# A change to a kernel

A Trainium2 kernel in Tile for eight cores. Each change is traced through the code before it is run; then its result is given, and at the end why.

## The inputs

From the reference program:

~~~python
kernel_name = 'mk_adj_resnorm_d4_adj_r2_ce3f48'
~~~

The reference program's inputs, by name, type and shape, before any split over the cores:

~~~text
x: bfloat16 [5120, 64]
adj: bfloat16 [5120, 5120]
L0_gnn_W_u: bfloat16 [64, 64]
L0_gnn_diag_u: bfloat16 [2048]
L0_gnn_par_u: bfloat16 [2]
L0_gnn_W_i: bfloat16 [64, 64]
L0_gnn_diag_i: bfloat16 [3072]
L0_gnn_par_i: bfloat16 [2]
L0_gnn_ln_gamma: bfloat16 [64]
L0_gnn_ln_beta: bfloat16 [64]
L2_gnn_W: bfloat16 [128, 64]
L2_gnn_b: bfloat16 [64]
L3_gnn_weight: bfloat16 [4, 64, 64]
L3_gnn_bias: bfloat16 [64]
~~~

## The kernel

This version passes the check below.

~~~python
from contextlib import ExitStack
import numpy as np
import ml_dtypes
import concourse.bass as bass
import concourse.tile as tile
from concourse import mybir
from concourse.masks import make_identity
BF = mybir.dt.bfloat16
F32 = mybir.dt.float32
ALU = mybir.AluOpType
ACTF = mybir.ActivationFunctionType
AX = mybir.AxisListType
ENG = mybir.EngineType
P = 128
NR = 8
MC = 5
F = 64
NPAN = 5
GROUPS = [list(range(8))]
LN_EPS = 1e-5
def input_shard_spec():
    c8 = ("core_a", "core_b", "hbm")
    return {"x": (c8, None), "adj": (c8, None)}
def _select_table():
    t = np.zeros((8, 40, 10), np.float32)
    for c in range(8):
        for m in range(5):
            q = c * 5 + m
            t[c, q, m if q < 16 else 5 + m] = 1.0
    return t.astype(ml_dtypes.bfloat16)
HOP = 0.13
PEHOP = 0.2
GATE = (15, 19)
LOADED = 22.8
ARRIVE = 4.25
NEXT = 0.795
HB = {0: (0, 0), 1: (1, 0), 2: (1, 1), 3: (2, 0), 4: (3, 0)}
HN = {0: 1, 1: 2, 2: 1, 3: 1}
class Order:
    def __init__(self, rings):
        self.free = {"pe": 0.0, "dve": 0.0, "act": 0.0, "pool": 0.0}
        self.done = {}
        self.waiting = {}
        self.ready = []
        self.count = 0
        self.rings = {tag: (n, []) for tag, n in rings.items()}
        self.wire = 0.0
    def add(self, key, eng, fn, deps=(), prio=0.0, at=0.0, slot=None, rel=None):
        deps = [d if isinstance(d, tuple) and len(d) == 2 and isinstance(d[1], float) else (d, None) for d in deps]
        t = dict(key=key, eng=eng, fn=fn, prio=(prio, self.count), at=at, slot=slot, rel=rel, left=0)
        self.count += 1
        for d, lat in deps:
            if d in self.done:
                self._arrive(t, d, lat)
            else:
                t["left"] += 1
                self.waiting.setdefault(d, []).append((t, lat))
        if not t["left"]:
            self.ready.append(t)
    def _arrive(self, t, d, lat):
        when, src = self.done[d]
        if lat is None:
            lat = 0.0 if src == "net" else PEHOP if "pe" in (src, t["eng"][0][0]) and not src == t["eng"][0][0] else HOP
            if src == "pe" and t["eng"][0][0] == "pe":
                lat = 0.0
        t["at"] = max(t["at"], when + lat)
    def _finish(self, key, when, src):
        self.done[key] = (when, src)
        for t, lat in self.waiting.pop(key, ()):
            self._arrive(t, key, lat)
            t["left"] -= 1
            if not t["left"]:
                self.ready.append(t)
    def run(self):
        while self.ready:
            cands = {}
            for t in self.ready:
                at = t["at"]
                if t["slot"]:
                    n, ring = self.rings[t["slot"]]
                    if len(ring) >= n:
                        if ring[-n] not in self.done:
                            continue
                        at = max(at, self.done[ring[-n]][0] + PEHOP)
                for e, dur in t["eng"]:
                    cands.setdefault(e, []).append((max(at, self.free[e]), t["prio"], dur, e, t))
            best = None
            for e, cs in cands.items():
                c = min(cs, key=lambda c: c[:2])
                if e == "pool":
                    c = min((d for d in cs if d[0] <= c[0] + 0.2), key=lambda c: (c[1], c[0]))
                if e in ("dve", "act"):
                    c = min((d for d in cs if d[0] <= c[0] + 0.3 * c[2]), key=lambda c: (c[1], c[0]))
                if best is None or c[:3] < best[:3]:
                    best = c
            start, _, dur, e, t = best
            if e == "pe":
                if start - self.free["pe"] > 0.3:
                    self.idle(int((16 if start < 9 else 15) * (start - self.free["pe"])))
            self.ready.remove(t)
            if t["slot"]:
                self.rings[t["slot"]][1].append(t["rel"])
            if len(t["eng"]) > 1:
                t["fn"](e)
            else:
                t["fn"]()
            self.free[e] = start + dur
            if e == "pool":
                go = max(start + 0.38, self.wire, min(LOADED, start + 4.2))
                self.wire = go + 0.364
                self._finish(t["key"], self.wire + 0.32, "net")
            else:
                self._finish(t["key"], start + dur, e)
        assert not self.waiting, list(self.waiting)[:5]
def kernel(tc, ins, outs):
    nc = tc.nc
    x, adj, out = ins["x"], ins["adj"], outs[0]
    table = nc.inline_tensor(_select_table(), name="chunk_select")
    with (
        tc.sbuf_pool(name="big", bufs=1) as big,
        tc.sbuf_pool(name="const", bufs=1) as cst,
        ExitStack() as late_pools,
        tc.manual_schedule(engines={ENG.PE, ENG.DVE, ENG.Activation, ENG.Pool, ENG.SP}),
    ):
        V, S, T = nc.vector, nc.scalar, nc.tensor
        early_pools = ExitStack()
        pacc = early_pools.enter_context(tc.psum_pool(name="pacc", bufs=1))
        ptr = early_pools.enter_context(tc.psum_pool(name="ptr", bufs=1))
        pz = early_pools.enter_context(tc.psum_pool(name="pz", bufs=1))
        pools = {}
        rings = {"tr": 3, "z": 1, "q": 3}
        turns = dict.fromkeys(rings, 0)
        def turn(tag, shape, dt, name):
            turns[tag] += 1
            pool = ptr if tag == "tr" else pz if tag == "z" else late("q")
            return pool.tile(shape, dt, name=name, tag=f"{tag}{turns[tag] % rings[tag]}")
        def late(which):
            if not pools:
                early_pools.close()
                pools["q"] = late_pools.enter_context(tc.psum_pool(name="psmall", bufs=1, reuse_waits="tile"))
                pools["acc"] = late_pools.enter_context(tc.psum_pool(name="pstage", bufs=1, reuse_waits="tile"))
            return pools[which]
        def sb(name, shape, dt=F32):
            return cst.tile(shape, dt, name=name)
        ident = sb("ident", [P, P], BF)
        make_identity(nc, ident[:])
        warm = sb("warm", [P, P], BF)
        V.memset(warm[:], 0.0)
        xb = sb("xb", [P, MC, F], BF)
        nc.sync.dma_start(out=xb[:], in_=x[:, :].rearrange("(m p) f -> p m f", p=P))
        wui = sb("wui", [F, 2, F], BF)
        d40 = sb("d40", [40, P], BF)
        par = sb("par", [P, 4], BF)
        nc.sync.dma_start(out=wui[:, 0, :], in_=ins["L0_gnn_W_u"][:, :])
        nc.gpsimd.dma_start(out=wui[:, 1, :], in_=ins["L0_gnn_W_i"][:, :])
        nc.gpsimd.dma_start(out=d40[0:16, :], in_=ins["L0_gnn_diag_u"][:].rearrange("(q p) -> q p", p=P))
        nc.gpsimd.dma_start(out=d40[16:40, :], in_=ins["L0_gnn_diag_i"][:].rearrange("(q p) -> q p", p=P))
        pid = S.partition_id()
        sel = sb("sel", [40, 10], BF)
        S.dma_start(out=sel[:], in_=table[bass.ds(pid, 1), :, :].rearrange("a q m -> (a q) m"))
        S.preload_act_table(ACTF.Sqrt)
        anat = {}
        gam = sb("gam", [P, F + 1], BF)
        vecs = sb("vecs", [P, 3, F], BF)
        for p in range(NPAN):
            for m in range(MC):
                t = big.tile([P, 1024], BF, name=f"an{p}_{m}")
                nc.sync.dma_start(out=t[:], in_=adj[m * P:(m + 1) * P, p * 1024:(p + 1) * 1024])
                anat[p, m] = t
                if (p, m) == (0, 0):
                    nc.sync.dma_start(out=par[:, 0:2], in_=ins["L0_gnn_par_u"][:].partition_broadcast(P))
                    nc.sync.dma_start(out=par[:, 2:4], in_=ins["L0_gnn_par_i"][:].partition_broadcast(P))
            if p == 1:
                nc.sync.dma_start(out=gam[:, 0:F], in_=ins["L0_gnn_ln_gamma"][:].partition_broadcast(P))
                nc.sync.dma_start(out=vecs[:, 0, :], in_=ins["L0_gnn_ln_beta"][:].partition_broadcast(P))
        V.memset(gam[:, F:F + 1], 1.0)
        bet, b2v, b3v = (vecs[:, i, :] for i in range(3))
        w2 = sb("w2", [P, 2, F], BF)
        w3r = sb("w3r", [F, 4, F], BF)
        def late_loads(after):
            for dst, src in (
                (b2v, ins["L2_gnn_b"][:].partition_broadcast(P)),
                (b3v, ins["L3_gnn_bias"][:].partition_broadcast(P)),
                (w2[0:F, 0, :], ins["L2_gnn_W"][64:128, :]),
                (w2[0:F, 1, :], ins["L2_gnn_W"][0:64, :]),
                (w3r[:], ins["L3_gnn_weight"][:, :, :].rearrange("k i o -> i k o")),
            ):
                load = nc.sync.dma_start(out=dst, in_=src)
                tc.add_manual_dep(load.ins, after.ins.name, mybir.DependencyInfo(mybir.DependencyClass.Sync, mybir.DependencyReason.DATA), reason="late load")
        epsc, onec = sb("epsc", [P, 1]), sb("onec", [P, 1])
        V.memset(epsc[:], LN_EPS)
        V.memset(onec[:], 1.0)
        cpad, u3, cw3 = sb("cpad", [P, MC, P], BF), sb("upad", [P, MC, P], BF), sb("cw3", [P, 4, F], BF)
        V.memset(cpad[:, :, F:P], 0.0)
        V.memset(u3[:, :, F:P], 0.0)
        V.memset(w2[F:P, :, :], 0.0)
        V.memset(cw3[F:P, :, :], 0.0)
        cenp, w3 = sb("cenp", [P, P], BF), sb("w3", [P, 4, F], BF)
        V.memset(cenp[:], 0.0)
        V.memset(w3[F:P, :, :], 0.0)
        zg = [sb(f"zg{p}", [P, NR, 80], BF) for p in range(NPAN)]
        for t in zg:
            V.memset(t[:, :, 64:65], 1.0)
        zr = [sb(f"zr{p}", [P, NR, F], BF) for p in range(NPAN)]
        rw = sb("rw", [F, 3, F], BF)
        V.tensor_scalar(rw[:, 0, :], ident[0:64, 0:64], -1.0 / 64, None, ALU.add)
        V.tensor_copy(out=cenp[0:F, 0:F], in_=rw[:, 0, :])
        STAGES = ("x1", "y", "b3", "b2", "b1")
        ev = {(s, m): sb(f"ev_{s}{m}", [P, NR, F], BF) for s in STAGES for m in range(MC)}
        ev.update({("o", m): sb(f"ev_o{m}", [P, NR * F], BF) for m in range(MC)})
        parts = [('z',), ('x1', 'y'), ('b3', 'b2'), ('b1', 'o')]
        outs_of = lambda s: [t[:] for t in zr + zg] if s == "z" else [ev[s, m][:] for m in range(MC)]
        with ExitStack() as opened:
            now = {}
            def collective(s):
                part = next(p for p in parts if s in p)
                if now.get("part") != part:
                    opened.close()
                    shared = [t for q in part for t in outs_of(q)]
                    cc = opened.enter_context(tc.collective(replica_groups=GROUPS, shared_outs=shared, sems=len(shared)))
                    now.update(part=part, cc=cc, sems=list(cc.sems))
                return now["cc"]
            collective("z")
            od = Order(rings)
            def broadcast(stage, dst, src, **pattern):
                cc = collective(stage)
                s = now["sems"].pop(0)
                inc = cc.remote_dma_broadcast_einops(dst, src, remote_sem=s, **pattern)
                cc.wait_inc(s, inc, acquire=[dst])
            def gather(key, dst, src, dep, prio):
                od.add(key, [("pool", 0.06)], lambda: broadcast("z" if key[0] == "zg" else key[1], dst, src, repeat="R p f -> S p R f"), [dep], prio)
            def vec(key, dur, fn, deps, prio, at=0.0):
                od.add(key, [("dve", dur)], fn, deps, prio, at)
            def act(key, dur, fn, deps, prio, at=0.0):
                od.add(key, [("act", dur)], fn, deps, prio, at)
            wps = turn("tr", [P, F], F32, "wps")
            for _ in range(40):
                T.matmul(wps[:], lhsT=warm[:], rhs=warm[:, 0:F], start=True, stop=True)
            od.free["pe"] = 2.5
            od.free["act"] = 3.5
            wm, pp, dsc = sb("wm", [F, 2]), sb("pp", [P, 2]), sb("dsc", [P, 2, MC])
            xt, e, et = sb("xt", [F, MC, P], BF), sb("e", [P, MC, F], BF), sb("et", [P, MC, F])
            ps = {}
            def emit_xt():
                ps["xt"] = turn("z", [F, MC, P], BF, "xtp")
                for m in range(MC):
                    T.transpose(ps["xt"][:, m, :], xb[:, m, :], ident[:])
            def emit_d():
                ps["d"] = turn("tr", [P, 10], F32, "dps")
                T.matmul(ps["d"][:], lhsT=d40[:], rhs=sel[:], start=True, stop=True)
            def emit_ep(i):
                ms = range(2 * i, min(2 * i + 2, MC))
                def f():
                    if i:
                        t = h_bank(1 + i)[:, 0:len(ms) * 3 * F].rearrange("p (m k f) -> p m k f", m=len(ms), k=3)
                    else:
                        t = turn("z", [P, 2, 3, F], F32, "ep0")
                    for j, m in enumerate(ms):
                        ps["e", m] = t[:, j, :, :]
                        T.matmul(t[:, j, :, :], lhsT=xt[:, m, :], rhs=rw[:], start=(j == 0), stop=(j == len(ms) - 1), skip_group_check=True)
                return f
            od.add("xtT", [("pe", 0.4)], emit_xt, prio=-5, at=2.5, slot="z", rel="xt")
            vec("xt", 0.4, lambda: V.tensor_copy(out=xt[:], in_=ps["xt"][:]), ["xtT"], -6)
            vec("wm", 0.14, lambda: V.tensor_reduce(wm[:], wui[:], AX.X, ALU.add), [], -5, at=3.0)
            vec("wc", 0.2, lambda: V.scalar_tensor_tensor(rw[:, 1:3, :], wm[:].unsqueeze(2).broadcast_to((F, 2, F)), -1.0 / 64, wui[:], ALU.mult, ALU.add), ["wm"], -5)
            vec("pp", 0.07, lambda: V.tensor_tensor(pp[:], par[:, 0:4:2], par[:, 1:4:2], ALU.mult), [], -5, at=3.85)
            for i in range(3):
                last = ("e", min(2 * i + 1, MC - 1))
                od.add(("ep", i), [("pe", 0.2)], emit_ep(i), ["xt", "wc"] + ["d"] * (i > 0), -5, slot=None if i else "z", rel=last)
            ex = sb("ex", [P, MC, F])
            for m in range(MC):
                act(("ex", m), 0.2, lambda m=m: S.copy(out=ex[:, m, :], in_=ps["e", m][:, 0, :]), [("ep", m // 2)], -5)
            od.add("d", [("pe", 0.06)], emit_d, [("ep", 0)], -4.5, at=3.9, slot="tr", rel="dsc1")
            for k in range(2):
                vec(f"dsc{k}", 0.13, lambda k=k: V.tensor_scalar(dsc[:, k, :], ps["d"][:, 5 * k:5 * k + 5], pp[:, k:k + 1], None, ALU.mult), ["d", "pp"], -5)
            for m in range(MC):
                vec(("et", m), 0.2, lambda m=m: V.scalar_tensor_tensor(et[:, m, :], ps["e", m][:, 1, :], dsc[:, 0, m:m + 1], ex[:, m, :], ALU.mult, ALU.add), ["dsc1", ("ex", m)], -4)
                vec(("e", m), 0.2, lambda m=m: V.scalar_tensor_tensor(e[:, m, :], ps["e", m][:, 2, :], dsc[:, 1, m:m + 1], et[:, m, :], ALU.mult, ALU.add), [("et", m)], -4)
            at, acc, seen = {}, {}, {}
            def flags(key, n):
                seen[key] = seen.get(key, 0) + 1
                return dict(start=seen[key] == 1, stop=seen[key] == n, skip_group_check=True)
            def h_bank(b):
                if b not in acc:
                    acc[b] = pacc.tile([P, 512], F32, name=f"acc_h{b}")
                return acc[b]
            def h_acc(o):
                b, j = HB[o]
                return b, h_bank(b)[:, j * 65:j * 65 + 65]
            def accumulator(s, o):
                if (s, o) not in acc:
                    acc[s, o] = late("acc").tile([P, F], F32, name=f"acc_{s}{o}", tag=f"acc{o}")
                return acc[s, o]
            def emit_t(p, m):
                def f():
                    tp = ps["T", p, m] = turn("tr", [P, 8, P], BF, f"tp{p}_{m}")
                    for b in range(8):
                        T.transpose(tp[:, b, :], anat[p, m][:, b * P:(b + 1) * P], ident[:])
                return f
            def emit_at(p, m):
                def f(eng):
                    t = at[p, m] = big.tile([P, 8, P], BF, name=f"at{p}_{m}")
                    if eng == "dve":
                        V.tensor_copy(out=t[:], in_=ps["T", p, m][:])
                    else:
                        S.copy(out=t[:], in_=ps["T", p, m][:])
                return f
            def emit_z(p, m):
                def f():
                    if ("z", p) not in ps:
                        ps["z", p] = turn("z", [P, NR, F], F32, f"zt{p}")
                    for b in range(8):
                        T.matmul(ps["z", p][:, b, :], lhsT=anat[p, m][:, b * P:(b + 1) * P], rhs=e[:, m, :], **flags(("z", p), 40))
                return f
            def emit_h(p, o, half):
                def f():
                    bank, a = h_acc(o)
                    for b in range(4 * half, 4 * half + 4):
                        T.matmul(a, lhsT=at[p, o][:, b, :], rhs=zg[p][:, b, 0:65], **flags(("h", bank), 40 * HN[bank]))
                return f
            zp, zm, gate = {}, {}, sb("gate", [1, 1], BF)
            for p in range(NPAN):
                for m in range(MC):
                    i = p * MC + m
                    arr = ARRIVE + NEXT * i + 0.2 * (i > 9)
                    od.add(("T", p, m), [("pe", 0.53)], emit_t(p, m), [("ep", 2)], prio=i + 0.5, at=arr, slot="tr", rel=("at", p, m))
                    od.add(("at", p, m), [("dve", 0.6), ("act", 0.9)], emit_at(p, m), [("T", p, m)], prio=i)
                    od.add(("z", p, m), [("pe", 0.265)], emit_z(p, m), [("e", m)], prio=i - 20, at=arr,
                           slot="z" if m == 0 else None, rel=("zp", p))
                    for half in range(2):
                        od.add(("h", p, m, half), [("pe", 0.1325)], emit_h(p, m, half), [("at", p, m), ("zg", p)], prio=100 + m * NPAN + p)
                zp[p], zm[p] = sb(f"zp{p}", [P, NR, F], BF), sb(f"zm{p}", [P, F], BF)
                zdone = [("z", p, m) for m in range(MC)]
                def emit_zp(eng, p=p):
                    (V.tensor_copy if eng == "dve" else S.copy)(out=zp[p][:], in_=ps["z", p][:])
                def emit_zr(p=p):
                    if p < 2:
                        nc.gpsimd.tensor_copy(out=gate[:], in_=anat[GATE[p] // MC, GATE[p] % MC][0:1, 0:1])
                    broadcast("z", zr[p][:], zp[p][:], rearrange="R p S f -> S p R f")
                od.add(("zp", p), [("act", 0.5), ("dve", 0.6)], emit_zp, zdone, -3)
                od.add(("zr", p), [("pool", 0.06)], emit_zr, [("zp", p)], prio=-50, at=ARRIVE + NEXT * (22 if p == 3 else GATE[min(p, 1)]))
                def reduce(p=p):
                    with nc.allow_low_precision("bf16 exchange operand"):
                        r = V.tensor_reduce(zm[p][:], zr[p][:].rearrange("p r f -> p f r"), AX.X, ALU.add)
                    if p == NPAN - 1:
                        late_loads(r)
                vec(("zm", p), 0.62, reduce, [("zr", p)], -3)
                gather(("zg", p), zg[p][:, :, 0:64], zm[p][:], ("zm", p), 0)
            xb2 = sb("xb2", [P, MC, F])
            bm, betc, b3c = sb("bm", [P, 2]), sb("betc", [P, F]), sb("b3c", [P, F])
            def emit_cp():
                ps["cp"] = turn("q", [P, 4, F], F32, "cp")
                T.matmul(ps["cp"][:], lhsT=cenp[:], rhs=w3[:], start=True, stop=True)
            for i, (n, src, dst, at0, dep) in enumerate((("bet", bet, betc, 14.5, []), ("b3", b3v, b3c, 0.0, [(("zm", NPAN - 1), 4.0)]))):
                vec(n + "m", 0.14, lambda i=i, src=src: V.tensor_reduce(bm[:, i:i + 1], src, AX.X, ALU.add), dep, 90 + 200 * i, at=at0)
                vec(n + "c", 0.14, lambda i=i, src=src, dst=dst: V.scalar_tensor_tensor(dst[:], bm[:, i:i + 1].broadcast_to((P, F)), -1.0 / 64, src, ALU.mult, ALU.add), [n + "m"], 90 + 200 * i)
            vec("xb2", 0.4, lambda: V.scalar_tensor_tensor(xb2[:], ex[:], 2.0, betc[:].unsqueeze(1).broadcast_to((P, MC, F)), ALU.mult, ALU.add), ["betc"], 90)
            act("w3a", 0.2, lambda: S.copy(out=w3[0:F, 0, :], in_=w3r[:, 3, :]), [(("zm", NPAN - 1), 4.0)], 290)
            act("w3b", 0.2, lambda: S.copy(out=w3[0:F, 1, :], in_=w3r[:, 2, :]), [(("zm", NPAN - 1), 4.0)], 290)
            act("w3c", 0.2, lambda: S.copy(out=w3[0:F, 3, :], in_=w3r[:, 0, :]), [(("zm", NPAN - 1), 4.0)], 290)
            vec("w3d", 0.14, lambda: V.tensor_tensor(w3[0:F, 2, :], w3r[:, 1, :], w3r[:, 3, :], ALU.subtract), [(("zm", NPAN - 1), 4.0)], 290)
            wm3 = sb("wm3", [F, 4])
            od.add("cp", [("pe", 0.14)], emit_cp, ["w3a", "w3b", "w3c", "w3d", ("g", "x1", 3)], 200, slot="q", rel="cw3")
            vec("cwm", 0.33, lambda: V.tensor_reduce(wm3[:], ps["cp"][0:F], AX.X, ALU.add), ["cp"], 300)
            vec("cw3", 0.33, lambda: V.scalar_tensor_tensor(cw3[0:F, :, :], wm3[:].unsqueeze(2).broadcast_to((F, 4, F)), -1.0 / 64, ps["cp"][0:F], ALU.mult, ALU.add), ["cwm"], 300)
            rdeg, xs = sb("rdeg", [P, MC]), sb("xs", [P, MC])
            tdeg = sb("tdeg", [P, MC, F + 1])
            x1, x1p, x2, xa = sb("x1", [P, MC, F], BF), sb("x1p", [P, MC, F]), sb("x2", [P, MC, F]), sb("xa", [P, MC, F])
            xw, fin = sb("xw", [P, MC, 3, F]), sb("fin", [P, MC, F])
            finb = sb("finb", [P, MC, F], BF)
            def stats(key, o, u, dep, pr, eps=epsc[:], deps=[]):
                st, mv, sd = sb(f"{key}st{o}", [P, 6]), sb(f"{key}mv{o}", [P, 2]), sb(f"{key}sd{o}", [P, 1])
                vec((key + "st", o), 0.135, lambda: V.bn_stats(st[:], u), [dep], pr)
                vec((key + "mv", o), 0.075, lambda: V.bn_aggr(mv[:], st[:]), [(key + "st", o)], pr)
                act((key + "sd", o), 0.19, lambda: S.activation(sd[:], mv[:, 1:2], ACTF.Sqrt, bias=eps), [(key + "mv", o)] + deps, pr)
                vec((key + "rs", o), 0.075, lambda: V.reciprocal(sd[:], sd[:]), [(key + "sd", o)], pr)
                return mv[:, 0:1], sd[:]
            def through(key, o, srct, dep, rhs, width, pr, deps=[]):
                t = sb(f"{key}t{o}", [P, P], BF)
                def tr():
                    ps[key, "T", o] = turn("q", [P, P], BF, f"{key}tp{o}")
                    T.transpose(ps[key, "T", o][:], srct, ident[:])
                def cpy(eng):
                    (V.tensor_copy if eng == "dve" else S.copy)(out=t[:], in_=ps[key, "T", o][:])
                def mm():
                    ps[key, o] = turn("q", [P, width // F, F], F32, f"{key}p{o}")
                    T.matmul(ps[key, o][:], lhsT=t[:], rhs=rhs[:], start=True, stop=True)
                od.add((key + "T", o), [("pe", 0.07)], tr, [dep], pr, slot="q", rel=(key + "c", o))
                od.add((key + "c", o), [("act", 0.18), ("dve", 0.14)], cpy, [(key + "T", o)], pr)
                od.add((key + "mm", o), [("pe", width / 1950)], mm, [(key + "c", o)] + deps, pr, slot="q", rel=(key + "rel", o))
            def units_done(s, o):
                return [("h", p, m, i) for p in range(NPAN) for m in range(MC) for i in range(2) if HB[m][0] == HB[o][0]] if s == "h" else [(s, o, k, i) for k in range(MC) for i in range(2)]
            def epi0(o, pr):
                a = lambda: h_acc(o)[1]
                sq, var, sd, t, u = sb(f"sq{o}", [P, F]), sb(f"var{o}", [P, 1]), sb(f"sd0{o}", [P, 1]), tdeg[:, o, :], sb(f"u{o}", [P, F])
                act(("sq", o), 0.2, lambda: S.activation(sq[:], a()[:, 0:64], ACTF.Square, scale=0.125, accum_out=var[:]), units_done("h", o), pr)
                vec(("t", o), 0.135, lambda: V.tensor_tensor(t, a(), gam[:], ALU.mult), [("sq", m) for m in range(MC) if HB[m][0] == HB[o][0]], pr)
                act(("sd0", o), 0.19, lambda: S.activation(sd[:], var[:], ACTF.Sqrt, bias=epsc[:]), [("sq", o)], pr)
                en = sb(f"en0{o}", [P, 1])
                vec(("u0", o), 0.196, lambda: V.scalar_tensor_tensor(u[:], xb2[:, o, :], sd[:], t[:, 0:F], ALU.mult, ALU.add), [("sd0", o), ("t", o), "xb2"], pr)
                act(("en0", o), 0.094, lambda: S.activation(en[:], sd[:], ACTF.Square, scale=LN_EPS ** 0.5), [("sd0", o)], pr + 1)
                mean, rs = stats("l0", o, u[:], ("u0", o), pr, en[:], [("en0", o)])
                vec(("x1", o), 0.223, lambda: V.tensor_scalar(x1[:, o, :], u[:], mean, rs, ALU.subtract, ALU.mult), [("l0rs", o)], pr)
                gather(("g", "x1", o), ev["x1", o][:], x1[:, o, :], ("x1", o), pr)
                act(("x1p", o), 0.33, lambda: S.activation(x1p[:, o, :], x1[:, o, :], ACTF.Identity, scale=0.9, bias=onec[:], accum_out=xs[:, o:o + 1]), [("x1", o)], pr + 60)
            yos = [sb(f"yo{o}", [P, F], BF) for o in range(MC)]
            def epi1(o, pr):
                a = lambda: acc["x1", o]
                j, os, mu, c = sb(f"j1{o}", [P, F]), sb(f"os{o}", [P, 1]), sb(f"mu{o}", [P, 1]), cpad[:, o, 0:F]
                vec(("os", o), 0.135, lambda: V.scalar_tensor_tensor(j[:], a()[:], -0.01, x1[:, o, :], ALU.mult, ALU.mult, accum_out=os[:]), units_done("x1", o), pr)
                vec(("mu", o), 0.075, lambda: V.scalar_tensor_tensor(mu[:], xs[:, o:o + 1], 1.0 / 64, os[:], ALU.mult, ALU.add), [("os", o), ("x1p", o)], pr)
                vec(("c", o), 0.223, lambda: V.tensor_scalar(c, x1p[:, o, :], os[:], mu[:], ALU.add, ALU.subtract), [("mu", o)], pr)
                j2, ssq, rs = sb(f"j1s{o}", [P, F]), sb(f"ssq{o}", [P, 1]), sb(f"l1rs{o}", [P, 1])
                through("y", o, cpad[:, o, :], ("c", o), w2, 128, pr)
                act(("l1sq", o), 0.24, lambda: S.activation(j2[:], c, ACTF.Square, scale=0.125, accum_out=ssq[:]), [("c", o)], pr + 1)
                act(("l1sd", o), 0.19, lambda: S.activation(rs[:], ssq[:], ACTF.Sqrt, bias=epsc[:]), [("l1sq", o)], pr + 1)
                vec(("l1rs", o), 0.075, lambda: V.reciprocal(rs[:], rs[:]), [("l1sd", o)], pr)
                yp = lambda k: ps["y", o][:, k, :]
                yo = yos[o]
                vec(("yo", o), 0.192, lambda: V.tensor_scalar(yo[:], yp(0), rs[:], None, ALU.mult), [("ymm", o), ("l1rs", o)], pr)
                gather(("g", "y", o), ev["y", o][:], yo[:], ("yo", o), pr)
                vec(("yrel", o), 0.196, lambda: V.scalar_tensor_tensor(xa[:, o, :], yp(1), rs[:], b2v, ALU.mult, ALU.add), [("yo", o)], pr + 5)
                act(("x2", o), 0.2, lambda: S.activation(x2[:, o, :], c, ACTF.Copy, scale=rs[:]), [("l1rs", o), ("c", o)], pr + 60)
            def epi2(o, pr):
                a = lambda: acc["y", o]
                zz, r, j, ss, bo = sb(f"zz{o}", [P, F]), sb(f"r{o}", [P, F]), sb(f"j2{o}", [P, F]), sb(f"ss{o}", [P, 1]), sb(f"bo3{o}", [P, F], BF)
                vec(("zz", o), 0.196, lambda: V.scalar_tensor_tensor(zz[:], a()[:], rdeg[:, o:o + 1], xa[:, o, :], ALU.mult, ALU.add), units_done("y", o) + [("yrel", o), "rdeg"], pr)
                vec(("ss", o), 0.135, lambda: V.scalar_tensor_tensor(j[:], zz[:], 0.0, zz[:], ALU.max, ALU.mult, accum_out=ss[:]), [("zz", o)], pr)
                act(("r", o), 0.147, lambda: S.activation(r[:], zz[:], ACTF.Relu), [("zz", o)], pr)
                act(("nr", o), 0.094, lambda: S.activation(ss[:], ss[:], ACTF.Sqrt), [("ss", o)], pr)
                vec(("nm", o), 0.07, lambda: V.tensor_scalar(ss[:], ss[:], 1e-12, None, ALU.max), [("nr", o)], pr)
                en = sb(f"en{o}", [P, 1])
                vec(("u3", o), 0.196, lambda: V.scalar_tensor_tensor(u3[:, o, 0:F], x2[:, o, :], ss[:], r[:], ALU.mult, ALU.add), [("nm", o), ("r", o), ("x2", o)], pr)
                act(("en", o), 0.1, lambda: S.activation(en[:], ss[:], ACTF.Square, scale=LN_EPS ** 0.5), [("nm", o)], pr + 1)
                mean, rs = stats("l2", o, u3[:, o, 0:F], ("u3", o), pr + 1, en[:], [("en", o)])
                through("b", o, u3[:, o, :], ("u3", o), cw3, 256, pr, ["cw3"])
                vec(("bo3", o), 0.192, lambda: V.tensor_scalar(bo[:], ps["b", o][:, 0, :], rs, None, ALU.mult), [("bmm", o), ("l2rs", o)], pr)
                gather(("g", "b3", o), ev["b3", o][:], bo[:], ("bo3", o), pr)
                act(("brel", o), 0.304, lambda: S.activation(xw[:, o, :, :], ps["b", o][:, 1:4, :], ACTF.Copy, scale=rs), [("bo3", o)], pr + 5)
                vec(("f0", o), 0.223, lambda: V.tensor_scalar(fin[:, o, :], u3[:, o, 0:F], mean, rs, ALU.subtract, ALU.mult), [("l2rs", o), ("bo3", MC - 1)], pr + 150)
                vec(("f1", o), 0.135, lambda: V.tensor_tensor(fin[:, o, :], fin[:, o, :], xw[:, o, 2, :], ALU.add), [("f0", o), ("brel", o)], pr + 150)
                vec(("f2", o), 0.135, lambda: V.tensor_tensor(fin[:, o, :], fin[:, o, :], b3c[:], ALU.add), [("f1", o)], pr + 150)
            def epi34(s, nxt, o, pr):
                bo = sb(f"bo_{s}{o}", [P, F], BF)
                k = 0 if s == "b3" else 1
                vec((s, "bo", o), 0.196, lambda: V.scalar_tensor_tensor(bo[:], acc[s, o][:], 2.0, xw[:, o, k, :], ALU.mult, ALU.add), units_done(s, o) + [("brel", o)], pr)
                gather(("g", nxt, o), ev[nxt, o][:], bo[:], (s, "bo", o), pr)
                if s == "b3":
                    vec(("fin", o), 0.135, lambda: V.tensor_tensor(finb[:, o, :], fin[:, o, :], bo[:], ALU.subtract), [("f2", o), (s, "bo", o)], pr + 150)
            def epi5(o, pr):
                a, ob, sq, rs = lambda: acc["b1", o][:], sb(f"ob{o}", [P, F], BF), sb(f"sq5{o}", [P, F]), sb(f"rs5{o}", [P, 1])
                act(("sq5", o), 0.24, lambda: S.activation(sq[:], a(), ACTF.Square, scale=0.125, accum_out=rs[:]), units_done("b1", o), pr)
                act(("sd5", o), 0.19, lambda: S.activation(rs[:], rs[:], ACTF.Sqrt, bias=epsc[:]), [("sq5", o)], pr)
                vec(("rs5", o), 0.075, lambda: V.reciprocal(rs[:], rs[:]), [("sd5", o)], pr)
                vec(("ob", o), 0.192, lambda: V.tensor_scalar(ob[:], a(), rs[:], None, ALU.mult), [("rs5", o)], pr)
                def fin_out():
                    g = ev["o", o]
                    broadcast("o", g[:], ob[:], repeat="R (a b) f -> S (R a) (b f)", sizes=dict(b=8))
                    for m, eng in {2: (), 3: (), 4: ((3, S), (2, S), (4, nc.sync))}.get(o, ((o, nc.sync),)):
                        eng.dma_start(out=out[:, :].rearrange("(r m a b) f -> m r a (b f)", m=MC, a=16, b=8)[m], in_=ev["o", m][:])
                od.add(("g", "o", o), [("pool", 0.06)], fin_out, [("ob", o)], pr)
            def unit(s, o, k, half):
                def f():
                    a = accumulator(s, o)
                    if s == "b1" and k == MC - 1 and half:
                        T.matmul(a[:], lhsT=ident[:], rhs=finb[:, o, :], **flags((s, o), 41))
                    for r in range(4 * half, 4 * half + 4):
                        kc = r * MC + k
                        T.matmul(a[:], lhsT=at[kc // 8, o][:, kc % 8, :], rhs=ev[s, k][:, r, :], **flags((s, o), 41 if s in ("y", "b1") else 40))
                    if s == "y" and k == o and half:
                        T.matmul(a[:], lhsT=ident[:], rhs=yos[o][:], **flags((s, o), 41))
                return f
            for o in range(MC):
                epi0(o, 100 + o)
            vec("rd0", 0.07, lambda: V.tensor_scalar(rdeg[:], tdeg[:, :, F], 1.0, 1.0, ALU.add, ALU.max), [("x1", m) for m in range(MC)], 160)
            vec("rdeg", 0.08, lambda: V.reciprocal(rdeg[:], rdeg[:]), ["rd0"], 160)
            reads = {"x1": lambda o: [((n, m), -10.0) for n in ("t", "sq") for m in range(MC)], "y": lambda o: [("os", o)], "b3": lambda o: [("zz", o)],
                     "b2": lambda o: [("b3", "bo", o)], "b1": lambda o: [("b2", "bo", o)]}
            for i, s in enumerate(STAGES):
                base = 200 * (i + 1)
                for o in range(MC):
                    for k in range(MC):
                        prio = base + 5 * o + k
                        for half in range(2):
                            od.add((s, o, k, half), [("pe", 0.1325)], unit(s, o, k, half), [("g", s, k)] + [("at", p, o) for p in range(NPAN)] + reads[s](o) + [("fin", o)] * (s == "b1" and k == MC - 1), prio)
                    pr = base - 50 + o
                    if s == "x1":
                        epi1(o, pr)
                    elif s == "y":
                        epi2(o, pr)
                    elif s == "b1":
                        epi5(o, pr)
                    else:
                        epi34(s, STAGES[i + 1], o, pr)
            def idle(n):
                if pools:
                    s = max((i for i, s in enumerate(STAGES) if ("g", s, 0) in od.done or (STAGES[max(i - 1, 0)], 0, MC - 1, 1) in od.done), default=0)
                    s = STAGES[s]
                    if (s, 0) in seen or s == "x1" or not all(d in od.done for d in reads[s](0)):
                        return
                    t = accumulator(s, 0)
                elif ("h", 0) in seen:
                    return
                else:
                    t = h_acc(0)[1]
                for _ in range(n):
                    T.matmul(t[:, 0:F], lhsT=warm[:], rhs=warm[:, 0:F], start=True, stop=True)
            od.idle = idle
            od.run()
~~~

## The check

Each version is built for the chip and then run in the instruction-level simulator with its race detector on. The run must end, and the outputs must be finite and agree with the reference within bounds. A version can fail by a data race, a semaphore race, a deadlock, NaN or inf, wrong values, a read of memory that it has not written, or a refusal by the build. The simulator fills memory that was never written with NaN and refuses most reads of bytes that still belong to an earlier tile. Tile gives a tile its slot at its first write; tiles of one tag take their slots in the order in which the code first writes them, while other ready work may be reordered; a deadlock over slots is found when the kernel is built.

## Change 1, to the kernel above

~~~diff
--- before.py
+++ after.py
@@ -31,8 +31,8 @@
 HOP = 0.13
 PEHOP = 0.2
 GATE = (15, 19)
-LOADED = 22.8
-ARRIVE = 4.25
+LOADED = 21.9
+ARRIVE = 3.3
 NEXT = 0.795
 HB = {0: (0, 0), 1: (1, 0), 2: (1, 1), 3: (2, 0), 4: (3, 0)}
 HN = {0: 1, 1: 2, 2: 1, 3: 1}
@@ -151,10 +151,11 @@
         wui = sb("wui", [F, 2, F], BF)
         d40 = sb("d40", [40, P], BF)
         par = sb("par", [P, 4], BF)
-        nc.sync.dma_start(out=wui[:, 0, :], in_=ins["L0_gnn_W_u"][:, :])
-        nc.gpsimd.dma_start(out=wui[:, 1, :], in_=ins["L0_gnn_W_i"][:, :])
+        S.dma_start(out=wui[:, 0, :], in_=ins["L0_gnn_W_u"][:, :])
         nc.gpsimd.dma_start(out=d40[0:16, :], in_=ins["L0_gnn_diag_u"][:].rearrange("(q p) -> q p", p=P))
         nc.gpsimd.dma_start(out=d40[16:40, :], in_=ins["L0_gnn_diag_i"][:].rearrange("(q p) -> q p", p=P))
+        nc.gpsimd.dma_start(out=par[:, 0:2], in_=ins["L0_gnn_par_u"][:].partition_broadcast(P))
+        nc.gpsimd.dma_start(out=par[:, 2:4], in_=ins["L0_gnn_par_i"][:].partition_broadcast(P))
         pid = S.partition_id()
         sel = sb("sel", [40, 10], BF)
         S.dma_start(out=sel[:], in_=table[bass.ds(pid, 1), :, :].rearrange("a q m -> (a q) m"))
@@ -168,8 +169,7 @@
                 nc.sync.dma_start(out=t[:], in_=adj[m * P:(m + 1) * P, p * 1024:(p + 1) * 1024])
                 anat[p, m] = t
                 if (p, m) == (0, 0):
-                    nc.sync.dma_start(out=par[:, 0:2], in_=ins["L0_gnn_par_u"][:].partition_broadcast(P))
-                    nc.sync.dma_start(out=par[:, 2:4], in_=ins["L0_gnn_par_i"][:].partition_broadcast(P))
+                    nc.sync.dma_start(out=wui[:, 1, :], in_=ins["L0_gnn_W_i"][:, :])
             if p == 1:
                 nc.sync.dma_start(out=gam[:, 0:F], in_=ins["L0_gnn_ln_gamma"][:].partition_broadcast(P))
                 nc.sync.dma_start(out=vecs[:, 0, :], in_=ins["L0_gnn_ln_beta"][:].partition_broadcast(P))
@@ -261,16 +261,16 @@
                 return f
             od.add("xtT", [("pe", 0.4)], emit_xt, prio=-5, at=2.5, slot="z", rel="xt")
             vec("xt", 0.4, lambda: V.tensor_copy(out=xt[:], in_=ps["xt"][:]), ["xtT"], -6)
-            vec("wm", 0.14, lambda: V.tensor_reduce(wm[:], wui[:], AX.X, ALU.add), [], -5, at=3.0)
+            vec("wm", 0.14, lambda: V.tensor_reduce(wm[:], wui[:], AX.X, ALU.add), [], -5, at=3.4)
             vec("wc", 0.2, lambda: V.scalar_tensor_tensor(rw[:, 1:3, :], wm[:].unsqueeze(2).broadcast_to((F, 2, F)), -1.0 / 64, wui[:], ALU.mult, ALU.add), ["wm"], -5)
-            vec("pp", 0.07, lambda: V.tensor_tensor(pp[:], par[:, 0:4:2], par[:, 1:4:2], ALU.mult), [], -5, at=3.85)
+            vec("pp", 0.07, lambda: V.tensor_tensor(pp[:], par[:, 0:4:2], par[:, 1:4:2], ALU.mult), [], -5, at=4.3)
             for i in range(3):
                 last = ("e", min(2 * i + 1, MC - 1))
                 od.add(("ep", i), [("pe", 0.2)], emit_ep(i), ["xt", "wc"] + ["d"] * (i > 0), -5, slot=None if i else "z", rel=last)
             ex = sb("ex", [P, MC, F])
             for m in range(MC):
                 act(("ex", m), 0.2, lambda m=m: S.copy(out=ex[:, m, :], in_=ps["e", m][:, 0, :]), [("ep", m // 2)], -5)
-            od.add("d", [("pe", 0.06)], emit_d, [("ep", 0)], -4.5, at=3.9, slot="tr", rel="dsc1")
+            od.add("d", [("pe", 0.06)], emit_d, [("ep", 0)], -4.5, at=3.6, slot="tr", rel="dsc1")
             for k in range(2):
                 vec(f"dsc{k}", 0.13, lambda k=k: V.tensor_scalar(dsc[:, k, :], ps["d"][:, 5 * k:5 * k + 5], pp[:, k:k + 1], None, ALU.mult), ["d", "pp"], -5)
             for m in range(MC):
@@ -323,7 +323,7 @@
                 for m in range(MC):
                     i = p * MC + m
                     arr = ARRIVE + NEXT * i + 0.2 * (i > 9)
-                    od.add(("T", p, m), [("pe", 0.53)], emit_t(p, m), [("ep", 2)], prio=i + 0.5, at=arr, slot="tr", rel=("at", p, m))
+                    od.add(("T", p, m), [("pe", 0.53)], emit_t(p, m), [], prio=i + 0.5, at=arr, slot="tr", rel=("at", p, m))
                     od.add(("at", p, m), [("dve", 0.6), ("act", 0.9)], emit_at(p, m), [("T", p, m)], prio=i)
                     od.add(("z", p, m), [("pe", 0.265)], emit_z(p, m), [("e", m)], prio=i - 20, at=arr,
                            slot="z" if m == 0 else None, rel=("zp", p))
~~~

### Trace

1. The diff, hunk by hunk.
 - `LOADED` 22.8 to 21.9 and `ARRIVE` 4.25 to 3.3: host-side times in `Order`. They move every `arr`, the `zr` start times and the modelled wire.
 - `wui[:, 0, :]` moves from the SP to the ACT DMA queue; `par[:, 0:2]` and `par[:, 2:4]` move from SP to the Pool queue.
 - `wui[:, 1, :]` moves from Pool to SP, after the load of `an0_0`.
 - `wm` gets `at=3.4`, `pp` gets `at=4.3`, `d` gets `at=3.6` (it takes a PSUM `tr` slot).
 - `("T", p, m)` loses its dependency on `("ep", 2)`; it uses the tags `tr0` to `tr2`.

2. DMA moves. Does every byte of `wui` and `par` still have a writer before its first read? `S.dma_start(out=wui[:, 0, :]...)` and `nc.sync.dma_start(out=wui[:, 1, :]...)` cover both halves; the two Pool DMAs cover `par[:, 0:4]`. All are issued before `od.run()` emits `wm` and `pp`, and Tile supplies the semaphores from tile accesses. These are plain loads with a bf16 destination, and `W_u` and `par` formerly came through SP, so they need no cast; SP and ACT suit plain loads. Closed.

3. Does a transpose still have its data without `("ep", 2)`? `emit_t` reads `anat[p, m]` (loaded by DMA) and `ident`. Neither comes from `ep`, and Tile tracks both. Closed as a data matter. What remains is the emission order, since `Order` decides the order of each engine's instructions.

4. `tr` ring. `wps` took turn 1, tag `tr1`. Later turns take `tr2`, `tr0`, `tr1`, `tr2`. From the fourth `tr` task on, `ring[-3]` must be in `done`: turn 5 needs turn 2's release `("at",0,0)`, turn 7 needs turn 4's. `wps` has no reader. Whatever the mix of `d` and `T`, the guard names the tile that leaves. Closed.

5. `z` ring, one slot. The guard is `slot="z" if m == 0 else None`. Only `z(p,0)` checks it, but `emit_z` makes the tile for whichever `m` comes first: `if ("z", p) not in ps: ps["z", p] = turn("z", ...)`. Question: can `z(1,1)` be emitted before `z(1,0)`? It needs only `("e", 1)` and its arrival, 3.3 + 0.795*6 = 8.07. `z(1,0)` also needs `("zp", 0)`. The times must be traced.

6. First trips.
 - PE: `xtT` 2.5 to 2.9. DVE: `xt` 3.1 to 3.5, `wm` 3.5 to 3.64, `wc` 3.77 to 3.97, so `ep0` may start at 4.17.
 - With its dependency gone, `T(0,0)` takes PE 3.3 to 3.83 and `T(0,1)`, arriving 4.095, takes 4.095 to 4.625. `ep0` slips to 4.625-4.825, `d` to 4.885, `ep1` to 5.085, `ep2` to 5.285.
 - DVE: `at(0,0)` 4.03-4.63 (the shorter duration wins the tie with ACT), `pp` to 4.70, `at(0,1)` 4.825-5.425, `dsc0` to 5.555, `dsc1` to 5.685.
 - ACT: `ex0` 5.025-5.225, then `ex1` to `ex4`, ending 6.025.

7. The `e` chain on DVE. `et0` 5.815-6.015, `et1` to 6.215, `e0` to 6.415, `e1` to 6.615, `et2` to 6.815, `et3` to 7.015, `e2` to 7.215, `e3` to 7.415, `et4` to 7.615, `e4` 7.745-7.945 (chosen over `at(0,4)` inside the 0.3*dur window). Meanwhile ACT takes `at(0,2)` 6.025-6.925 and `at(0,3)` to 7.825.

8. PE in the middle. `T(0,2)` 5.285-5.815, `T(0,3)` to 6.345, `T(0,4)` 6.48-7.01. `z(0,0)` waits for the slot release `("e",1)` at 6.615+0.2 and runs 7.01-7.275. Then `z(0,1)` to 7.54, `z(0,2)` to 7.805, `z(0,3)` to 8.07. `z(0,4)` needs `e4`: 7.945+0.2 = 8.145.

9. The decision at PE time 8.07. Candidates by start: `T(1,0)` (8.07, priority 5.5), `T(1,1)` (8.07, priority 6.5), `z(1,1)` (8.07, priority 6-20 = -14), `z(0,4)` (8.145, priority -16). The start is compared first, so `z(0,4)` loses; between the other three the lowest priority number wins, so `z(1,1)` is emitted. The starts of `T(1,0)` and `z(1,1)` agree only to rounding; if the PE free time is below 8.07 by a last bit, `T(1,0)` goes first to 8.6, then `z(0,4)` to 8.865, then `z(1,1)`.

10. Can `zp0` come first in either branch? It starts at the earliest at 8.145+0.265+0.2 = 8.61 and, in the second branch, at 9.065; `z(1,1)` is available at 8.07 and 8.865 and outranks every `T`. `z(1,0)` could start no earlier than about 9.3. So in both branches `z(1,1)` calls `turn("z", ...)` while `zt0`, same tag `z0`, has not been read by `zp0`.

11. Consequence. `zt1` needs the one `z0` slot at its first write, so `z(1,1)` waits for the release of `zt0`, whose last accessor is `emit_zp(0)`. That copy needs all five `z(0,m)`, including `z(0,4)`. In the first branch `z(0,4)` is behind `z(1,1)` in the manually ordered PE stream: `z(1,1)` waits for `zp0`, `zp0` for `z(0,4)`, `z(0,4)` for `z(1,1)`. That is a cycle. In the second branch `z(0,4)` is ahead, so engine order alone has no cycle, but the slot is asked for before its releasing reader is emitted; what the builder then does is not in the printed lines.

12. Did the old constants avoid this? `wm` ran at 3.0, `ep2` ended near 4.6 ahead of every `T`, and the `e` chain ended near 7. `z(0,4)` ran behind `T(0,3)`, at about 7.9, and `zp0` ended near 8.9; `z(1,1)` arrived only at 9.02, while `T(1,0)` kept PE busy until about 9.2, and by then `z(1,0)` could start too and had the lower priority number. `z(1,0)` came first, so the missing guard on `m > 0` never mattered. The resolution is consistent with a passing version.

13. Remaining places. `idle` before the first `T` (gap 0.4, six matmuls) writes `h_acc(0)` in bank `acc_h0`; `ep1` and `ep2` use `acc_h2` and `acc_h3`. No overlap, closed. `LOADED` only alters modelled network times; collective semaphores are popped in emission order, identical on every core since one program is built. Closed.

14. Weighing. Operands, writers and the `tr` ring close. The fault is the emission order around tag `z0`: later `e` tasks and earlier arrivals let `z(1,1)` pass the unguarded slot check before `z(0,4)` or at least before `zp0`. The forecast is a wait cycle over the slot, found at the build. The main doubt is the rounding tie at 8.07.

Verdict before the run: it deadlocks (chance of passing: 6 in 100).

### Result

The version deadlocked.

~~~text
concourse.bass_interp.DeadlockException: Deadlock detected!
Tile zt1_618 (needed by I-619, InstMatmult from kernel.py::313) is waiting for a slot of tag 'z0' of pool 'pz' (bufs=1); all of that tag's slots are held by zt0_579.
If the tiles on a line above must be live at the same time, raise bufs= for their tag or give some of them another tag.
Core 0, ins I-620, InstMatmult from kernel.py::313 deadlocked waiting for instruction I-619, InstMatmult from kernel.py::313 to start in instruction I-620
Core 0, ins I-621, InstMatmult from kernel.py::313 deadlocked waiting for instruction I-620, InstMatmult from kernel.py::313 to start in instruction I-621
Core 0, ins I-623, InstMatmult from kernel.py::313 deadlocked waiting for instruction I-622, InstMatmult from kernels/tile_own_c
~~~

## Trying a fix

Steps 5, 9 and 11 found it: `z(1,1)` makes its tile unguarded. The message's `zt1_618`, needed by I-619, wants tag `z0`, held by `zt0_579`; I-620 and I-621 queue behind it. The message is cut within I-623's line. The tile-maker must be the guarded `("z", p, 0)`.

~~~diff
--- before.py
+++ after.py
@@ -326,5 +326,5 @@
                     od.add(("T", p, m), [("pe", 0.53)], emit_t(p, m), [], prio=i + 0.5, at=arr, slot="tr", rel=("at", p, m))
                     od.add(("at", p, m), [("dve", 0.6), ("act", 0.9)], emit_at(p, m), [("T", p, m)], prio=i)
-                    od.add(("z", p, m), [("pe", 0.265)], emit_z(p, m), [("e", m)], prio=i - 20, at=arr,
+                    od.add(("z", p, m), [("pe", 0.265)], emit_z(p, m), [("e", m)] + [("z", p, 0)] * (m > 0), prio=i - 20, at=arr,
                            slot="z" if m == 0 else None, rel=("zp", p))
                     for half in range(2):
~~~

Each `zt` is now made by `z(p,0)`, whose slot check waits until `("zp", p - 1)` is emitted, and every z product of the previous panel precedes that copy. The added edges form no cycle, and the count of 40 matmuls and the PSUM banks stay the same. The `tr`, `q` and `acc` tags have guards that name their last readers. The remaining risk is a fault in the earlier arrivals that this deadlock hid, which looks small. Chance of passing: 88 in 100.

The patched version passed the check.

The run confirms that ordering the later chunks behind `("z", p, 0)` removes the deadlock and that no other fault stops the check; the patched version was not run on a chip. It cures the fault and keeps every line of the change. It gives up only the freedom to start a panel with a later chunk. "Must" is too strong: for `m > 0` and `p > 0`, a dependency on `("zp", p - 1)` would guard the tile too. In panel 0 there is no such copy: the slot check of `z(0,0)` waits for `("e", 1)`, the release of the tile `ep0`.

## Why change 1 failed

The one slot of a tag stays taken until the last accessor of its tile has run; the message shows it held by `zt0_579`. The guard `slot="z" if m == 0 else None` therefore holds only if chunk 0 creates the tile, while `emit_z` lets any chunk do so. Before the change only the modelled times and priorities kept `z(p, 0)` first. In the patched version a dependency does.

On a chip. The build stops while the instructions are being ordered, so no program exists and nothing reaches a chip.

The trace in hindsight. The forecast of a deadlock was right, by the right cause. Steps 5 and 9 to 11 decided it. On the doubt at 8.07, the numbers in the message point to the first branch: 38 numbers lie between `zt0_579` and `zt1_618`, too few for the 40 matmuls of panel 0 if tiles and instructions share one counter. They agree with the 32 matmuls of `z(0,0)` to `z(0,3)`, the four DVE instructions `e2`, `e3`, `et4` and `e4`, and likely the tile and copy of `at(0,4)`. Step 12's times for the passing kernel are a sketch without a full trace, and step 11 left the second branch to builder behaviour that no run here tested.

To carry over. When host-side times or dependencies in a static scheduler change, check that every task which may create a tile, not only the first chunk by name, is ordered behind the release of the slot's previous tile.
